# A change to a kernel

A Trainium2 kernel in Tile for eight cores. Each change is traced through the code before it is run; then its result is given, and at the end why.

## The inputs

From the reference program:

~~~python
kernel_name = 'mk_flamingo_gated_d1_seqx_r4_ba3ac8'
~~~

The reference program's inputs, by name, type and shape, before any split over the cores:

~~~text
x: bfloat16 [32, 128, 512]
ctx_2048: bfloat16 [32, 128, 512]
g_xattn: bfloat16 [1]
g_ffn: bfloat16 [1]
L0_xattn_Wq: bfloat16 [128, 128]
L0_xattn_bq: bfloat16 [128]
L0_xattn_Wk: bfloat16 [128, 128]
L0_xattn_bk: bfloat16 [128]
L0_xattn_Wv: bfloat16 [128, 128]
L0_xattn_bv: bfloat16 [128]
L0_ffn_rms_weight: bfloat16 [512]
L0_ffn_router_w: bfloat16 [512, 8]
L0_ffn_w_gate: bfloat16 [8, 512, 256]
L0_ffn_w_up: bfloat16 [8, 512, 256]
L0_ffn_w_down: bfloat16 [8, 256, 512]
L0_ffn_sw_gate: bfloat16 [512, 256]
L0_ffn_sw_up: bfloat16 [512, 256]
L0_ffn_sw_down: bfloat16 [256, 512]
~~~

## The kernel

This version passes the check below.

~~~python
import numpy as np
import ml_dtypes
import concourse.tile as tile
from concourse import mybir
A = mybir.AluOpType
AF = mybir.ActivationFunctionType
BF = mybir.dt.bfloat16
F32 = mybir.dt.float32
I32 = mybir.dt.int32
U32 = mybir.dt.uint32
ET = mybir.EngineType
AX = mybir.AxisListType
NB = 4
NE = 8
T = 64
BOUND = 64.0 * 4.0
def input_shard_spec():
    eight = ("core_a", "core_b", "hbm")
    return {"x": (eight, None, None), "ctx_2048": (eight, None, None)}
class Op:
    __slots__ = ("eng", "dur", "deps", "fn", "prio", "acq", "rel", "end", "start", "n", "lag", "use")
class Sched:
    HOP, SELF = 0.2, 0.1
    def __init__(self, res):
        self.t = dict(PE=8.8, ACT=8.8, DVE=8.8, POOL=8.8)
        self.free = {k: [0.0] * n for k, n in res.items()}
        self.held = {}
        self.ops, self.last = [], {}
    def op(self, eng, dur, deps, fn, prio, acq=None, rel=None, lag=0.0, use=None):
        o = Op()
        o.use = use
        o.eng, o.dur, o.fn, o.prio, o.acq, o.rel, o.lag = eng, dur, fn, prio, acq, rel, lag
        o.deps = [d for d in deps if d is not None]
        o.end = o.start = None
        o.n = len(self.ops)
        self.ops.append(o)
        return o
    def load(self, t):
        o = Op()
        o.eng, o.end = "DMA", t
        return o
    def est(self, o):
        t = 0.0
        for d in o.deps:
            if d.end is None:
                return None
            t = max(t, d.end + (self.SELF if d.eng == o.eng else self.HOP))
        if o.acq is not None and o.acq not in self.held:
            f = [x for x in self.free[o.acq[0]] if x is not None]
            if not f:
                return None
            t = max(t, min(f) + self.HOP)
        return t + o.lag
    def run(self):
        todo = list(self.ops)
        while todo:
            best = {}
            for o in todo:
                e = self.est(o)
                if e is not None:
                    engs = self.t if o.eng == "ALL" else (o.eng,)
                    at = max(e, max(self.t[k] for k in engs)) if o.eng != "ALL" else e
                    best.setdefault(o.eng, []).append((at, o))
            pick = None
            for eng, c in best.items():
                t0 = min(at for at, _ in c)
                now = max(t0, self.t[eng]) if eng != "ALL" else t0
                at, o = min(((at, o) for at, o in c if at <= now + 1e-6),
                            key=lambda z: ((z[1].prio(now) if callable(z[1].prio) else z[1].prio), z[1].n))
                if pick is None or at < pick[0]:
                    pick = (at, o)
            assert pick is not None, [(o.eng, o.n) for o in todo]
            at, o = pick
            todo.remove(o)
            r = None
            if o.acq is not None:
                if o.acq not in self.held:
                    fr = self.free[o.acq[0]]
                    i = min((x, i) for i, x in enumerate(fr) if x is not None)[1]
                    fr[i] = None
                    self.held[o.acq] = i
                r = self.held[o.acq]
            elif o.rel is not None or o.use is not None:
                r = self.held[o.rel if o.rel is not None else o.use]
            dur = o.dur * (1.5 if o.eng == "PE" and at < 30 else 1.0)
            o.start, o.end = at, at + dur
            o.fn(r)
            if o.rel is not None:
                self.free[o.rel[0]][self.held.pop(o.rel)] = o.end
            if o.eng == "ALL":
                for k in self.t:
                    self.t[k] = max(self.t[k], at) + 0.3
            else:
                self.t[o.eng] = o.end
                self.last[o.eng] = o
def _consts():
    p = np.arange(128)
    ident = np.eye(128, dtype=np.float32)
    ipad = np.zeros((128, 2, 4, 32), np.float32)
    for g in range(2):
        for j in range(4):
            for d in range(16):
                ipad[64 * g + 16 * j + d, g, j, d] = 1.0
    ones = np.ones((128, 128), np.float32)
    blk = (p[:, None] // 32 == np.arange(4)[None, :]).astype(np.float32)
    aug = (p % 32 == 16).astype(np.float32)[:, None]
    iota = np.tile(np.arange(8, dtype=np.float32)[None, :], (128, 1))
    return np.concatenate([ident, ipad.reshape(128, 256), ones, blk, aug, iota], axis=1)
def kernel(tc, ins, outs):
    nc = tc.nc
    out = outs[0]
    x, ctx = ins["x"], ins["ctx_2048"]
    ctab = _consts()
    NCONST = ctab.shape[1]
    table = nc.inline_tensor(ctab.astype(ml_dtypes.bfloat16))
    from contextlib import ExitStack
    with ExitStack() as es:
        cp = es.enter_context(tc.sbuf_pool(name="const", bufs=1))
        wk = es.enter_context(tc.sbuf_pool(name="work", bufs=2))
        pp = es.enter_context(tc.psum_pool(name="psum", bufs=1))
        Sb = [pp.tile([128, 2, 512], F32, name=f"S{i}") for i in range(2)]
        Ob = pp.tile([128, 4, 4, 17], F32, name="O")
        Gb = [pp.tile([128, 512], F32, name=f"G{i}") for i in range(2)]
        Db = pp.tile([128, 512], F32, name="D")
        def ctile(shape, dt, name):
            return cp.tile(shape, dt, name=name)
        cst = ctile([128, NCONST], BF, "cst")
        xs = [ctile([128, 512], BF, f"xs{b}") for b in range(NB)]
        cs = [ctile([128, 512], BF, f"cs{b}") for b in range(NB)]
        wqkv = [ctile([128, 128], BF, f"w{n}") for n in "qkv"]
        bqk = ctile([128, 2], BF, "bqk")
        bv = ctile([128, 1], BF, "bv")
        gts = ctile([128, 2], BF, "gts")
        rmsw = ctile([128, 4], BF, "rmsw")
        rw = ctile([128, 4, NE], BF, "rw")
        dma = nc.sync.dma_start
        with nc.allow_non_contiguous_dma("small vectors"):
            dma(out=xs[0][:], in_=x[0])
            dma(out=cst[:], in_=table[:, :])
            dma(out=wqkv[1][:], in_=ins["L0_xattn_Wk"][:, :])
            dma(out=cs[0][:], in_=ctx[0])
            dma(out=wqkv[0][:], in_=ins["L0_xattn_Wq"][:, :])
            for i, n in enumerate("qk"):
                dma(out=bqk[:, i:i + 1], in_=ins[f"L0_xattn_b{n}"][:].unsqueeze(1))
            dma(out=wqkv[2][:], in_=ins["L0_xattn_Wv"][:, :])
            dma(out=xs[1][:], in_=x[1])
            dma(out=cs[1][:], in_=ctx[1])
            dma(out=gts[:, 0:1], in_=ins["g_xattn"][:].partition_broadcast(128))
            dma(out=gts[:, 1:2], in_=ins["g_ffn"][:].partition_broadcast(128))
            dma(out=bv[:], in_=ins["L0_xattn_bv"][:].unsqueeze(1))
            dma(out=rmsw[:], in_=ins["L0_ffn_rms_weight"][:].rearrange("(k p) -> p k", p=128))
            dma(out=rw[:], in_=ins["L0_ffn_router_w"][:, :].rearrange("(k p) e -> p k e", p=128))
        for b in range(2, NB):
            dma(out=xs[b][:], in_=x[b])
            dma(out=cs[b][:], in_=ctx[b])
        wg, wu, wd = [None] * 9, [None] * 9, [None] * 9
        order = [8] + list(range(8))
        for e in order:
            wg[e] = ctile([128, 4, 256], BF, f"wg{e}")
            wu[e] = ctile([128, 4, 256], BF, f"wu{e}")
            wd[e] = ctile([128, 2, 512], BF, f"wd{e}")
            sg = ins["L0_ffn_sw_gate"][:, :] if e == 8 else ins["L0_ffn_w_gate"][e]
            su = ins["L0_ffn_sw_up"][:, :] if e == 8 else ins["L0_ffn_w_up"][e]
            sd = ins["L0_ffn_sw_down"][:, :] if e == 8 else ins["L0_ffn_w_down"][e]
            dma(out=wg[e][:], in_=sg.rearrange("(k p) f -> p k f", p=128))
            dma(out=wu[e][:], in_=su.rearrange("(k p) f -> p k f", p=128))
            dma(out=wd[e][:], in_=sd.rearrange("(k p) f -> p k f", p=128))
        ident = cst[:, 0:128]
        ipad = cst[:, 128:384].rearrange("p (g c) -> p g c", g=2)
        ones = cst[:, 384:512]
        blk = cst[:, 512:516]
        augc = cst[:, 516:517]
        iota8 = cst[:, 517:525]
        mhalf = ctile([128, 1], F32, "mhalf")
        warm = ctile([128, 1], F32, "warm")
        nc.vector.memset(mhalf[:], -0.5)
        nc.scalar.activation(warm[:], mhalf[:], AF.Exp)
        xn = [ctile([128, 512], BF, f"xn{b}") for b in range(NB)]
        qT = [ctile([128, 2, 512], BF, f"qT{b}") for b in range(NB)]
        kT = [ctile([128, 2, 512], BF, f"kT{b}") for b in range(NB)]
        va = [ctile([128, 4, 8, 17], BF, f"va{b}") for b in range(NB)]
        x1 = [ctile([128, 512], F32, f"x1_{b}") for b in range(NB)]
        On = [ctile([128, 4, 128], BF, f"On{b}") for b in range(NB)]
        hn = [ctile([128, 512], BF, f"hn{b}") for b in range(NB)]
        hT = [ctile([128, 4, 128], BF, f"hT{b}") for b in range(NB)]
        wde = [ctile([128, NE], BF, f"wde{b}") for b in range(NB)]
        aT = [ctile([128, 9, 2, 128], BF, f"aT{b}") for b in range(NB)]
        qkmax = ctile([128, 2, NB, 2], F32, "qkmax")
        wqT = ctile([128, 2, 128], BF, "wqT")
        wkT = ctile([128, 2, 128], BF, "wkT")
        wvT = ctile([128, 128], BF, "wvT")
        qkb = ctile([128, 4], F32, "qkb")
        gt = ctile([128, 2], F32, "gt")
        gbv = ctile([128, 1], F32, "gbv")
        augf = ctile([128, 1], F32, "augf")
        blkf = ctile([128, 4], F32, "blkf")
        sch = Sched(dict(S=2, G=2, D=1, O=1, P=8, a0=8))
        op = sch.op
        L = {}
        for i, n in enumerate(["x0", "cst", "wk", "c0", "wq", "bqk", "bqk", "wv", "x1", "c1", "gts", "gts", "bv", "rmsw", "rw", "x2", "c2", "x3", "c3"]):
            L[n] = sch.load(10.9 + 0.4 * i)
        for i, e in enumerate(order):
            for j, n in enumerate(("wg", "wu", "wd")):
                L[n, e] = sch.load(18.5 + 0.72 * (3 * i + j))
        nop = lambda r: None
        mm = nc.tensor.matmul
        V = nc.vector
        small = lambda shape, tag, dt=F32, bufs=2: wk.tile(shape, dt, tag=tag, name=tag, bufs=bufs)
        S0 = 0.5
        def w_mm(wt, i, ncol):
            rhs = cst[:, 128:384] if ncol == 256 else ident
            o1 = op("PE", 0.13, [L["cst"], L["w" + "qkv"[i]]], lambda r: mm(Gb[r][:, 0:ncol], lhsT=wqkv[i][:], rhs=rhs, start=True, stop=True), S0, acq=("G", "w", i))
            dst = wt[:].rearrange("p a b -> p (a b)") if ncol == 256 else wt[:]
            return op("ACT", 0.27, [o1], lambda r: nc.scalar.copy(dst, Gb[r][:, 0:ncol]), S0, rel=("G", "w", i))
        wk_ok = w_mm(wkT, 1, 256)
        wq_ok = w_mm(wqT, 0, 256)
        def qkb_mm(r):
            for i in range(2):
                for g in range(2):
                    mm(Db[:, 2 * i + g:2 * i + g + 1], lhsT=ipad[:, g, :], rhs=bqk[:, i:i + 1], start=True, stop=True)
        def qkb_fin(r):
            V.tensor_copy(augf[:], augc)
            V.tensor_copy(blkf[:], blk)
            V.tensor_copy(qkb[:], Db[:, 0:4])
            V.tensor_scalar(qkb[:, 2:4], qkb[:, 2:4], augf[:, 0:1], None, op0=A.add)
        o = op("PE", 0.1, [L["cst"], L["bqk"]], qkb_mm, S0, acq=("D", "b"))
        qkb_ok = op("DVE", 0.5, [o], qkb_fin, S0, rel=("D", "b"))
        wv_ok = w_mm(wvT, 2, 128)
        o = op("ACT", 0.1, [L["gts"]], lambda r: nc.scalar.activation(gt[:], gts[:], AF.Tanh), 1.5)
        gt_ok = op("DVE", 0.1, [o, L["bv"]], lambda r: V.tensor_scalar(gbv[:], bv[:], gt[:, 0:1], None, op0=A.mult), 1.5)
        def blank(b, prio):
            def f(r):
                nc.gpsimd.memset(va[b][:, :, :, 16:17], 1.0)
                nc.gpsimd.memset(On[b][:], 0.0)
            def f2(r):
                for t in (hn, hT, wde):
                    nc.gpsimd.memset(t[b][:], 0.0)
            o = op("POOL", 0.6, [L["x%d" % b]], f, prio)
            return op("POOL", 0.9, [o], f2, prio + 3)
        def prep(b, prio, act):
            z = {}
            def f1(r):
                z["st"], z["mv"], z["ve"], z["rs"] = small([128, 6], "st1"), small([128, 2], "mv1"), small([128, 1], "ve1"), small([128, 1], "rs1")
                V.bn_stats(z["st"][:], xs[b][:])
            o = op("DVE", 0.6, [L["x%d" % b]], f1, prio)
            o = op("DVE", 0.08, [o], lambda r: V.bn_aggr(z["mv"][:], z["st"][:]), prio)
            o = op("DVE", 0.07, [o], lambda r: V.tensor_scalar(z["ve"][:], z["mv"][:, 1:2], 1e-5, None, op0=A.add), prio)
            o = op("POOL", 0.5, [o], lambda r: nc.gpsimd.tensor_tensor(z["rs"][:], z["ve"][:], mhalf[:], A.pow), 0)
            xn_ok = op("DVE", 0.33, [o], lambda r: V.tensor_scalar(xn[b][:], xs[b][:], z["mv"][:, 0:1], z["rs"][:, 0:1], op0=A.subtract, op1=A.mult), prio)
            z["blank"] = blank(b, prio)
            ok = {}
            def proj(which, g, on_act):
                wt, src, dst, c0 = (wqT, xn[b], qT[b], 0) if which == "q" else (wkT, cs[b], kT[b], 2)
                dep = [wq_ok, xn_ok] if which == "q" else [wk_ok, L["c%d" % b]]
                key = ("G", "p", b, which, g)
                o = op("PE", 0.27, dep, lambda r: mm(Gb[r][:], lhsT=wt[:, g, :], rhs=src[:], start=True, stop=True), prio, acq=key)
                bias = qkb[:, c0 + g:c0 + g + 1]
                if on_act:
                    ok[which, g] = op("ACT", 0.57, [o, qkb_ok], lambda r: nc.scalar.activation(dst[:, g, :], Gb[r][:], AF.Identity, bias=bias), prio, rel=key)
                else:
                    ok[which, g] = op("DVE", 0.66, [o, qkb_ok], lambda r: V.tensor_scalar(dst[:, g, :], Gb[r][:], bias, None, op0=A.add), prio, rel=key)
            proj("k", 0, act)
            proj("q", 0, act)
            proj("k", 1, False)
            proj("q", 1, False)
            key = ("G", "p", b, "v")
            def fv_(r):
                for kc in range(4):
                    mm(Gb[r][:, kc * 128:kc * 128 + 128], lhsT=cs[b][:, kc * 128:kc * 128 + 128], rhs=wvT[:], start=True, stop=True)
            o = op("PE", 0.27, [wv_ok, L["c%d" % b]], fv_, prio, acq=key)
            ok["v"] = op("DVE", 0.6, [o, z["blank"]], lambda r: V.tensor_copy(va[b][:, :, :, 0:16], Gb[r][:].rearrange("p (k h d) -> p k h d", k=4, h=8)), prio, rel=key)
            def am(i, t):
                return lambda r: V.tensor_reduce(out=qkmax[:, i, b, :], in_=t[:], axis=AX.X, op=A.max, apply_absolute_value=True)
            ok["mx"] = [op("DVE", 1.14, [ok["k", 0], ok["k", 1]], am(1, kT[b]), prio),
                        op("DVE", 1.14, [ok["q", 0], ok["q", 1]], am(0, qT[b]), prio)]
            return ok
        flags = {}
        def bound(b, deps, prio):
            prod, bm = ctile([128, 2], F32, f"prod{b}"), ctile([1, 1], F32, f"bm{b}")
            flag = ctile([1, 1], I32, f"flag{b}")
            flags[b] = flag
            key = ("G", "bd", b)
            def f2(r):
                for j in range(4):
                    mm(Gb[r][0:1, j * 2:j * 2 + 2], lhsT=blkf[:, j:j + 1], rhs=prod[:], start=True, stop=True)
            o = op("DVE", 0.08, deps, lambda r: V.tensor_tensor(prod[:], qkmax[:, 0, b, :], qkmax[:, 1, b, :], A.mult), prio)
            o = op("PE", 0.15, [o, qkb_ok], f2, prio, acq=key)
            o = op("DVE", 0.08, [o], lambda r: V.tensor_reduce(out=bm[:], in_=Gb[r][0:1, 0:8], axis=AX.X, op=A.max), prio, rel=key)
            return op("DVE", 0.08, [o], lambda r: V.tensor_scalar(flag[:], bm[:], BOUND, None, op0=A.is_gt), prio)
        def true_max(b):
            mx = small([128, 2, 4, 4], "mx")
            for g in range(2):
                for qc in range(4):
                    for j in range(4):
                        ps = Sb[j % 2][:, (j // 2) % 2, :]
                        mm(ps, lhsT=qT[b][32 * j:32 * j + 32, g, qc * 128:qc * 128 + 128], rhs=kT[b][32 * j:32 * j + 32, g, :], start=True, stop=True)
                        V.reduce_max(mx[:, g, qc, j:j + 1], ps, axis=AX.X)
            for g in range(2):
                ps = Sb[0][:, g, :]
                for qc in range(4):
                    nm = small([128, 4, 32], "nm", BF)
                    V.memset(nm[:], 0.0)
                    V.tensor_scalar(nm[:, :, 16:17], mx[:, g, qc, :].unsqueeze(2), -1.0, None, op0=A.mult)
                    mm(ps[:, qc * 128:qc * 128 + 128], lhsT=nm[:].rearrange("p a b -> p (a b)"), rhs=ident, start=True, stop=True)
                V.tensor_tensor(qT[b][:, g, :], qT[b][:, g, :], ps, A.add)
        Pt = {}
        scored = {}
        def score_mm(h, s):
            u, r, hh = h // 8, h // 2 % 4, h % 2
            b, g = divmod(u, 2)
            for i in range(2):
                j = 2 * hh + i
                mm(Sb[s][:, i, :], lhsT=kT[b][32 * j:32 * j + 32, g, r * 128:r * 128 + 128], rhs=qT[b][32 * j:32 * j + 32, g, :], start=True, stop=True)
        def exp_(h, s):
            nc.scalar.activation(Pt[h][:], Sb[s][:], AF.Exp, scale=0.25)
        def guard(bs):
            def f(r):
                fvs = [nc.values_load(flags[b][0:1, 0:1], min_val=0, max_val=1) for b in bs]
                for b, fv in zip(bs, fvs):
                    with tc.If(fv > 0):
                        true_max(b)
                        if b == 0:
                            for h in sorted(scored, key=lambda h: h not in Pt):
                                score_mm(h, scored[h])
                                if h in Pt:
                                    exp_(h, scored[h])
            return f
        preps = {0: prep(0, 0.9, True)}
        flag_ok = {0: bound(0, preps[0]["mx"], 0.2)}
        guards = {0: op("ALL", 0.0, [flag_ok[0]], guard([0]), 0, lag=0.4)}
        for b in range(1, NB):
            preps[b] = prep(b, 3.0 if b == 1 else 5.0 + b, False)
            flag_ok[b] = bound(b, preps[b]["mx"], 3.0)
        exps, avs, on_ok = {}, {}, {}
        def ffn_waits(now):
            return any(o.end is None and o.prio >= 4 and o.eng == "PE" and (lambda e: e is not None and e <= now)(sch.est(o)) for o in bulk)
        bulk = []
        def score_prio(now):
            s = sch.free["S"]
            ok = [x for x in s if x is not None]
            pair = len(ok) == 2 and max(ok) + sch.HOP <= now
            lastS = getattr(sch.last.get("PE"), "prio", None) is score_prio
            if pair or lastS or sch.t["ACT"] < now + 0.25 or not ffn_waits(now):
                return 0.5
            return 9.0
        for h in range(64):
            u, r, hh = h // 8, h // 2 % 4, h % 2
            b, g = divmod(u, 2)
            if h == 16:
                guards[1] = op("ALL", 0.0, [flag_ok[1], exps[13]], guard([1]), 0, lag=0.1)
            if h == 32:
                guards[2] = guards[3] = op("ALL", 0.0, [flag_ok[2], flag_ok[3], exps[29]], guard([2, 3]), 0, lag=0.1)
            def f_s(r_, h=h):
                if guards[0].end is None:
                    scored[h] = r_
                score_mm(h, r_)
            def f_e(r_, h=h):
                Pt[h] = small([128, 2, 512], "P", BF, bufs=8)
                exp_(h, r_)
            def f_a(r_, h=h, u=u, r=r, hh=hh, b=b, g=g):
                P = Pt.pop(h)
                for i in range(2):
                    j = 2 * hh + i
                    for qc in range(4):
                        first = h % 8 == 0 and i == 0 and qc == 0
                        last = h % 8 == 7 and i == 1 and qc == 3
                        mm(Ob[:, qc, j, :], lhsT=P[:, i, qc * 128:qc * 128 + 128], rhs=va[b][:, r, 4 * g + j, :], start=first, stop=last, skip_group_check=True)
            pk = preps[b]
            o = op("PE", 0.30, [pk["k", g], pk["q", g], exps.get(h - 2)] + ([guards[b]] if b else []), f_s, score_prio, acq=("S", h))
            o2 = op("POOL", 0.0, [], nop, 0) if False else None
            exps[h] = op("ACT", 0.91, [o], f_e, 1.0, rel=("S", h))
            prev = avs.get(h - 1)
            avs[h] = op("PE", 0.21, [exps[h], pk["v"], guards[0], prev if h % 8 else None, avs.get(h - 8)], f_a, 1.0, acq=("O", u))
            if h % 8 == 7:
                rc = {}
                def f_r(r_, rc=rc):
                    rc["t"] = small([128, 4, 4], "rc")
                    V.reciprocal(rc["t"][:], Ob[:, :, :, 16])
                def f_n(r_, rc=rc, b=b, g=g):
                    V.tensor_tensor(On[b][:, :, 64 * g:64 * g + 64].rearrange("p q (h d) -> p q h d", h=4), Ob[:, :, :, 0:16],
                                    rc["t"][:].unsqueeze(3).to_broadcast([128, 4, 4, 16]), A.mult)
                o = op("DVE", 0.17, [avs[h]], f_r, 0.5)
                on_ok[u] = op("DVE", 0.34, [o], f_n, 0.5, rel=("O", u))
        a_ok, x1_ok = {}, {}
        def unit(u):
            b, g = divmod(u, 2)
            rs_ = slice(64 * g, 64 * g + 64)
            tk = rs_
            c = 0.6 + 0.01 * u
            z = {}
            key = ("G", "t1", u)
            def f_t1(r):
                for qc in range(4):
                    mm(Gb[r][:, qc * 128:qc * 128 + 128], lhsT=On[b][:, qc, :], rhs=ident, start=True, stop=True)
            def f_x1(r):
                V.scalar_tensor_tensor(x1[b][rs_, :], Gb[r][rs_, :], gt[rs_, 0:1], xs[b][rs_, :], op0=A.mult, op1=A.add)
            def f_bn(r):
                z["st"], z["mv"], z["ve"], z["rs"] = small([128, 6], "st2"), small([128, 2], "mv2"), small([128, 1], "ve2"), small([128, 1], "rs2")
                V.bn_stats(z["st"][rs_, :], x1[b][rs_, :])
            o = op("PE", 0.27, [on_ok[u], gt_ok], f_t1, c, acq=key)
            x_ok = op("DVE", 0.66, [o], f_x1, c, rel=key)
            o = op("DVE", 0.6, [x_ok], f_bn, c)
            o = op("DVE", 0.08, [o], lambda r: V.bn_aggr(z["mv"][rs_, :], z["st"][rs_, :]), c)
            o = op("DVE", 0.07, [o], lambda r: V.tensor_scalar(z["ve"][rs_, :], z["mv"][rs_, 1:2], 1.0 + 1e-6, 1e-11, op0=A.mult, op1=A.add), c)
            o = op("POOL", 0.5, [o], lambda r: nc.gpsimd.tensor_tensor(z["rs"][rs_, :], z["ve"][rs_, :], mhalf[rs_, :], A.pow), 0)
            h_ok = op("DVE", 0.45, [o, preps[b]["v"]], lambda r: V.tensor_scalar(hn[b][rs_, :], x1[b][rs_, :], z["mv"][rs_, 0:1], z["rs"][rs_, 0:1], op0=A.subtract, op1=A.mult), c)
            if g == 1:
                x1_ok[b] = op("DVE", 0.33, [h_ok], lambda r: V.tensor_scalar(x1[b][:], x1[b][:], gbv[:, 0:1], None, op0=A.add), 8)
            key2 = ("G", "t2", u)
            def f_t2(r):
                for kc in range(4):
                    mm(Gb[r][:, kc * 64:kc * 64 + 64], lhsT=hn[b][:, kc * 128:kc * 128 + 128], rhs=ident[:, tk], start=True, stop=True)
            def f_hT(r):
                V.tensor_tensor(hT[b][:, :, tk], Gb[r][:, 0:256].rearrange("p (k t) -> p k t", k=4), rmsw[:].unsqueeze(2).to_broadcast([128, 4, 64]), A.mult)
            o = op("PE", 0.14, [h_ok], f_t2, c, acq=key2)
            hT_ok = op("DVE", 0.34, [o, L["rmsw"]], f_hT, c, rel=key2)
            key3 = ("G", "lg", u)
            def f_lg(r):
                for kc in range(4):
                    mm(Gb[r][:, 0:8], lhsT=hT[b][:, kc, :], rhs=rw[:, kc, :], start=(kc == 0), stop=(kc == 3))
            def f_m8(r):
                for n, w, dt in (("m8", 8, F32), ("ix", 8, U32), ("ixf", 8, F32), ("d", 4, F32), ("oh", 8, F32)):
                    z[n] = small([128, w], n, dt)
                V.max(z["m8"][rs_, :], Gb[r][rs_, 0:8])
            o = op("PE", 0.1, [hT_ok, L["rw"]], f_lg, c, acq=key3)
            m_ok = op("DVE", 0.08, [o], f_m8, c, use=key3)
            i_ok = op("DVE", 0.08, [m_ok], lambda r: V.max_index(z["ix"][rs_, :], z["m8"][rs_, :], Gb[r][rs_, 0:8]), c, rel=key3)
            o = op("DVE", 0.07, [m_ok], lambda r: V.tensor_tensor(z["d"][rs_, 0:1], z["m8"][rs_, 0:1], z["m8"][rs_, 1:2], A.subtract), c)
            o = op("ACT", 0.1, [o], lambda r: nc.scalar.activation(z["d"][rs_, 1:2], z["d"][rs_, 0:1], AF.Tanh, scale=0.5), 0)
            i_ok = op("DVE", 0.07, [i_ok], lambda r: V.tensor_copy(z["ixf"][rs_, 0:2], z["ix"][rs_, 0:2]), c)
            o1 = op("DVE", 0.07, [o], lambda r: V.tensor_scalar(z["d"][rs_, 2:3], z["d"][rs_, 1:2], 0.25, 0.25, op0=A.mult, op1=A.add), c)
            o2 = op("DVE", 0.07, [o], lambda r: V.tensor_scalar(z["d"][rs_, 3:4], z["d"][rs_, 1:2], -0.25, 0.25, op0=A.mult, op1=A.add), c)
            def f_oh(r):
                V.tensor_scalar(z["oh"][rs_, :], iota8[rs_, :], z["ixf"][rs_, 0:1], z["d"][rs_, 2:3], op0=A.is_equal, op1=A.mult)
            def f_oh2(r):
                z["oh2"] = small([128, 8], "oh2")
                V.tensor_scalar(z["oh2"][rs_, :], iota8[rs_, :], z["ixf"][rs_, 1:2], z["d"][rs_, 3:4], op0=A.is_equal, op1=A.mult)
            o1 = op("DVE", 0.13, [o1, i_ok], f_oh, c)
            o2 = op("DVE", 0.13, [o2, i_ok], f_oh2, c)
            o = op("DVE", 0.07, [o1, o2], lambda r: V.tensor_tensor(wde[b][rs_, :], z["oh"][rs_, :], z["oh2"][rs_, :], A.add), c)
            def f_D(r):
                z["D"] = small([128, NE, T], "Dg", BF)
                nc.gpsimd.tensor_tensor(z["D"][:], ident[:, tk].unsqueeze(1).to_broadcast([128, NE, T]), wde[b][:].unsqueeze(2).to_broadcast([128, NE, T]), A.mult)
            o = op("POOL", 1.0, [o], f_D, 0.5)
            key4 = ("G", "wb", u)
            o = op("PE", 0.27, [o], lambda r: mm(Gb[r][:], lhsT=ones, rhs=z["D"][:].rearrange("p e t -> p (e t)"), start=True, stop=True), c, acq=key4)
            def f_wb(r):
                z["wb"] = small([128, NE, T], "wb", BF, bufs=3)
                nc.scalar.copy(z["wb"][:].rearrange("p e t -> p (e t)"), Gb[r][:])
            wb_ok = op("ACT", 0.57, [o], f_wb, 0.5, rel=key4)
            for es_ in ([8], [0, 1], [2, 3], [4, 5], [6, 7]):
                n = len(es_)
                key = ("G", "gu", u, es_[0])
                y = {}
                def f_gu(r, es_=es_):
                    G = Gb[r][:].rearrange("p (w e f t) -> p w e f t", w=2, e=2, f=2)
                    for ei, e in enumerate(es_):
                        for wi, w in enumerate((wg[e], wu[e])):
                            for fc in range(2):
                                for kc in range(4):
                                    mm(G[:, wi, ei, fc, :], lhsT=w[:, kc, fc * 128:fc * 128 + 128], rhs=hT[b][:, kc, tk], start=(kc == 0), stop=(kc == 3))
                gs = lambda r, i, n=n: Gb[r][:, 256 * i:256 * i + 128 * n]
                f2 = lambda t, n=n: t[:, 0:n].rearrange("p e f t -> p (e f t)")
                def f_th(r, y=y, gs=gs, f2=f2):
                    y["th"] = small([128, 2, 2, T], "th", BF, bufs=3)
                    nc.scalar.activation(f2(y["th"]), gs(r, 0), AF.Tanh, scale=0.5)
                def f_s(r, y=y, gs=gs, f2=f2):
                    y["s"] = small([128, 2, 2, T], "s", BF, bufs=3)
                    V.scalar_tensor_tensor(f2(y["s"]), f2(y["th"]), 1.0, gs(r, 0), op0=A.add, op1=A.mult)
                p = 4.0 + 0.02 * u
                o = op("PE", 0.53 * n, [hT_ok] + [L[w, e] for e in es_ for w in ("wg", "wu")], f_gu, p, acq=key)
                bulk.append(o)
                o = op("ACT", 0.26 if n == 2 else 0.16, [o], f_th, 0.5, use=key)
                o = op("DVE", 0.34 if n == 2 else 0.2, [o], f_s, 0.55, use=key)
                if es_[0] == 8:
                    def f_a8(r, y=y, gs=gs):
                        V.scalar_tensor_tensor(aT[b][:, 8, :, tk], y["s"][:, 0], 0.5, gs(r, 1).rearrange("p (f t) -> p f t", f=2), op0=A.mult, op1=A.mult)
                    a_ok[u, 8] = op("DVE", 0.2, [o], f_a8, 0.55, rel=key)
                else:
                    def f_a0(r, y=y, gs=gs, f2=f2):
                        y["a0"] = small([128, 2, 2, T], "a0", BF, bufs=8)
                        V.tensor_tensor(f2(y["a0"]), f2(y["s"]), gs(r, 1), A.mult)
                    def f_w(r, y=y, e0=es_[0]):
                        nc.gpsimd.tensor_tensor(aT[b][:, e0:e0 + 2, :, tk], y["a0"][:], z["wb"][:, e0:e0 + 2, :].unsqueeze(2).to_broadcast([128, 2, 2, T]), A.mult)
                    o = op("DVE", 0.34, [o], f_a0, 0.55, rel=key)
                    o = op("POOL", 0.63, [o, wb_ok], f_w, 1.0)
                    for e in es_:
                        a_ok[u, e] = o
        def finish(b, Dn, c0, n):
            ob = small([128, n], f"ob{n}", BF)
            every = small([128, 8, n], f"every{n}", BF)
            V.scalar_tensor_tensor(ob[:], Dn, gt[:, 1:2], x1[b][:, c0:c0 + n], op0=A.mult, op1=A.add)
            return ob, every
        def send(b, ob, every, c0, n):
            with tc.collective(replica_groups=[list(range(8))], shared_outs=[every[:]], sems=1) as cc:
                (recv,) = cc.sems
                inc = cc.remote_dma_broadcast_einops(every[:], ob[:], remote_sem=recv, repeat="R p f -> S p R f")
                cc.wait_inc(recv, inc, acquire=[every[:]])
            nc.sync.dma_start(out=out[:, :, c0:c0 + n].rearrange("(r j) c l -> j c r l", j=NB)[b], in_=every[:])
        def batch_down(b):
            halves = ((0, 512),) if b < NB - 1 else ((0, 256), (256, 256))
            for hi, (c0, n) in enumerate(halves):
                key = ("D" if hi == 0 else "G", "dn", b, hi)
                cnt = [0]
                ds = []
                for e in order:
                    def f(r, e=e, c0=c0, n=n, cnt=cnt, key=key):
                        D = Db if key[0] == "D" else Gb[r]
                        for fc in range(2):
                            mm(D[:, 0:n], lhsT=aT[b][:, e, fc, :], rhs=wd[e][:, fc, c0:c0 + n], start=(cnt[0] == 0), stop=(cnt[0] == 17))
                            cnt[0] += 1
                    o = op("PE", 0.53 * n / 512, [a_ok[2 * b, e], a_ok[2 * b + 1, e], L["wd", e]], f, 4.0 + 0.02 * (2 * b + 1) + 0.01 + 0.001 * hi, acq=key)
                    bulk.append(o)
                    ds.append(o)
                z = {}
                def f_fin(r, z=z, c0=c0, n=n, key=key):
                    z["ob"], z["ev"] = finish(b, (Db if key[0] == "D" else Gb[r])[:, 0:n], c0, n)
                def f_send(r, z=z, c0=c0, n=n):
                    send(b, z["ob"], z["ev"], c0, n)
                o = op("DVE", 0.66 * n / 512, ds + [x1_ok[b]], f_fin, 0.5, rel=key)
                op("POOL", 0.1, [o], f_send, 2.0)
        for u in range(8):
            unit(u)
            if u % 2 == 1:
                batch_down(u // 2)
        with tc.manual_schedule(engines={ET.PE, ET.Activation, ET.DVE, ET.Pool}):
            sch.run()
        for o in sch.ops:
            assert o.end is not None
        print("MODEL", {k: round(v, 1) for k, v in sch.t.items()}, [(u, round(exps[8 * u].start, 1)) for u in range(8)], [round(guards[b].start, 1) for b in range(4)])
~~~

## The check

Each version is built for the chip and then run in the instruction-level simulator with its race detector on. The run must end, and the outputs must be finite and agree with the reference within bounds. A version can fail by a data race, a semaphore race, a deadlock, NaN or inf, wrong values, a read of memory that it has not written, or a refusal by the build. The simulator fills memory that was never written with NaN and refuses most reads of bytes that still belong to an earlier tile. Tile gives a tile its slot at its first write; tiles of one tag take their slots in the order in which the code first writes them, while other ready work may be reordered; a deadlock over slots is found when the kernel is built. The race detector takes semaphore waits and drains, with what follows from them, as order. Queue order serves between TensorE's matmuls and transposes, except in the row-tile case below; on another engine it does not order a compute instruction's write after an earlier compute instruction's read, whatever the distance. It also counts as data races, when nothing orders them, two engines on one PSUM bank and 32-partition quadrant, reads included; two matmuls from different row tiles of one tiling mode into one bank and quadrant; and two Pool instructions in which different Q7 cores both read or both write the same 16 partitions, the cores being counted from each operand's start partition. A wait on an engine's compute instruction covers its earlier compute instructions. Most reads of SBUF or PSUM bytes last written under another tensor's name are refused, padding included.

## Change 1, to the kernel above

~~~diff
--- before.py
+++ after.py
@@ -237,12 +237,13 @@
                     nc.gpsimd.memset(t[b][:], 0.0)
             o = op("POOL", 0.6, [L["x%d" % b]], f, prio)
             return op("POOL", 0.9, [o], f2, prio + 3)
+        after = [None]
         def prep(b, prio, act):
             z = {}
             def f1(r):
                 z["st"], z["mv"], z["ve"], z["rs"] = small([128, 6], "st1"), small([128, 2], "mv1"), small([128, 1], "ve1"), small([128, 1], "rs1")
                 V.bn_stats(z["st"][:], xs[b][:])
-            o = op("DVE", 0.6, [L["x%d" % b]], f1, prio)
+            o = op("DVE", 0.6, [L["x%d" % b], after[-1]], f1, prio)
             o = op("DVE", 0.08, [o], lambda r: V.bn_aggr(z["mv"][:], z["st"][:]), prio)
             o = op("DVE", 0.07, [o], lambda r: V.tensor_scalar(z["ve"][:], z["mv"][:, 1:2], 1e-5, None, op0=A.add), prio)
             o = op("POOL", 0.5, [o], lambda r: nc.gpsimd.tensor_tensor(z["rs"][:], z["ve"][:], mhalf[:], A.pow), 0)
@@ -251,7 +252,7 @@
             ok = {}
             def proj(which, g, on_act):
                 wt, src, dst, c0 = (wqT, xn[b], qT[b], 0) if which == "q" else (wkT, cs[b], kT[b], 2)
-                dep = [wq_ok, xn_ok] if which == "q" else [wk_ok, L["c%d" % b]]
+                dep = [wq_ok, xn_ok] if which == "q" else [wk_ok, L["c%d" % b], after[-1]]
                 key = ("G", "p", b, which, g)
                 o = op("PE", 0.27, dep, lambda r: mm(Gb[r][:], lhsT=wt[:, g, :], rhs=src[:], start=True, stop=True), prio, acq=key)
                 bias = qkb[:, c0 + g:c0 + g + 1]
@@ -267,7 +268,7 @@
             def fv_(r):
                 for kc in range(4):
                     mm(Gb[r][:, kc * 128:kc * 128 + 128], lhsT=cs[b][:, kc * 128:kc * 128 + 128], rhs=wvT[:], start=True, stop=True)
-            o = op("PE", 0.27, [wv_ok, L["c%d" % b]], fv_, prio, acq=key)
+            o = op("PE", 0.27, [wv_ok, L["c%d" % b], after[-1]], fv_, prio, acq=key)
             ok["v"] = op("DVE", 0.6, [o, z["blank"]], lambda r: V.tensor_copy(va[b][:, :, :, 0:16], Gb[r][:].rearrange("p (k h d) -> p k h d", k=4, h=8)), prio, rel=key)
             def am(i, t):
                 return lambda r: V.tensor_reduce(out=qkmax[:, i, b, :], in_=t[:], axis=AX.X, op=A.max, apply_absolute_value=True)
@@ -329,8 +330,7 @@
         flag_ok = {0: bound(0, preps[0]["mx"], 0.2)}
         guards = {0: op("ALL", 0.0, [flag_ok[0]], guard([0]), 0, lag=0.4)}
         for b in range(1, NB):
-            preps[b] = prep(b, 3.0 if b == 1 else 5.0 + b, False)
-            flag_ok[b] = bound(b, preps[b]["mx"], 3.0)
+            preps[b] = None
         exps, avs, on_ok = {}, {}, {}
         def ffn_waits(now):
             return any(o.end is None and o.prio >= 4 and o.eng == "PE" and (lambda e: e is not None and e <= now)(sch.est(o)) for o in bulk)
@@ -346,10 +346,14 @@
         for h in range(64):
             u, r, hh = h // 8, h // 2 % 4, h % 2
             b, g = divmod(u, 2)
-            if h == 16:
-                guards[1] = op("ALL", 0.0, [flag_ok[1], exps[13]], guard([1]), 0, lag=0.1)
-            if h == 32:
-                guards[2] = guards[3] = op("ALL", 0.0, [flag_ok[2], flag_ok[3], exps[29]], guard([2, 3]), 0, lag=0.1)
+            if h in (0, 10, 24):
+                nb = {0: 1, 10: 2, 24: 3}[h]
+                after.append(exps.get(h - 1))
+                preps[nb] = prep(nb, 3.0, False)
+                flag_ok[nb] = bound(nb, preps[nb]["mx"], 2.0)
+                after.pop()
+            if h in (16, 32, 48):
+                guards[b] = op("ALL", 0.0, [flag_ok[b], exps[h - 3]], guard([b]), 0, lag=0.1)
             def f_s(r_, h=h):
                 if guards[0].end is None:
                     scored[h] = r_
~~~

### Trace

1. The hunks, in order.
- `after = [None]`: a Python list of extra dependencies; no buffer.
- `f1` op (bn_stats): adds `after[-1]`; tags st1, mv1, ve1, rs1, two slots each.
- `proj`: adds `after[-1]` to the k matmul; writes Gb (two banks).
- `fv_`: the same for the v matmul into Gb.
- Old loop: `preps[b] = None` for b=1..3; preps and bounds are no longer built there.
- Head loop: at h=0, 10, 24 it builds prep and bound for 1, 2, 3 at priorities 3.0 and 2.0. Guards now come at h=16, 32, 48, one batch each. Touched, among others: Gb, qT, kT, va, qkmax, flag, and Sb inside the `If`.

2. Is any name used before it is filled? Trip h=0: `exps.get(-1)` is None, appended, and `op` drops it with `if d is not None`. `prep(1)` and `bound(1)` run at once, then the list is popped. Trip h=10: the dependency is exps[9], which exists since h=9. Trip h=24: exps[23] exists. All `after[-1]` reads happen inside the `prep` call, before `after.pop()`, so closures run later do not read the list. `pk = preps[b]` is first needed for b=1 at h=16 (filled at 0), b=2 at 32 (filled at 10), b=3 at 48 (filled at 24). `unit` runs after the loop, so `preps[b]["v"]` is never a subscript of None.

3. Guards. At h=16 b=1, at h=32 b=2, at h=48 b=3; `guards[b]` is set before the line `([guards[b]] if b else [])` of the same trip. The dependencies are flag_ok[b] and exps[13], exps[29], exps[45]. The final print reads guards[0..3]; all exist. The flags come one per `values_load` from `flags[b]`, which `bound(b)` set when built. All key lookups are met.

4. Can the host scheduler run in a circle? Prep 2 needs exps[9]; exps[9] belongs to b=0 and needs prep 0 and S slots. Prep 3 needs exps[23]; those need guards[1], hence flag_ok[1], hence prep 1, which has no gate. exps[32] needs guards[2], hence prep 2. exps[48] needs prep 3. No edge points from an early head to a later prep, so `assert pick is not None` is not reached this way.

5. Slots in `free["G"]`: each prep key is acquired by a PE op and released by one DVE op (for batch 0's k0 and q0, one ACT op) that needs qkb_ok, or `z["blank"]` for v. Neither needs a second G bank. `bound` acquires on f2 and releases on the reduce, which has only that dependency. The long holder is `("G","dn",3,1)`, which holds one bank for 18 matmuls; its e-steps need aT pieces that use the other bank. Prep 3 is over by then, because exps[48] waits for guards[3] and avs[48] waits for `pk["v"]`. No hold-and-wait appears.

6. Tags st1, mv1, ve1, rs1 have two slots for four preps. Could a third tile be first written before an older one is last read? Prep 0's last reader is xn, ahead of the q projection and so of score 0. Prep 2 starts after exps[9], so prep 0 is gone and only preps 1 and 2 may overlap. Prep 3 starts after exps[23], which needs guards[1], flag_ok[1] and the q maximum of prep 1, after its xn. At most two are live; the gating is tighter than before.

7. Zeroing. `f2` in `blank` clears hn, hT and wde, and `h_ok` waits only for `preps[b]["v"]`, which waits for `f`, not `f2`. Would a late `f2` wipe a real hn? `blank` got no `after` edge: its dependency is `L["x%d" % b]`, modelled at about 18 µs at the latest. Its priority is now 3.0 and 6.0, against 7 and 10, or 8 and 11, for batches 2 and 3. The Pool queue is nearly empty that early, while unit(4) and unit(6) need attention heads up to 39 and 55. So the clear precedes the write, and Tile tracks the overlap in emission order.

8. Does late prep data reach its readers? score_mm for b needs `pk["k", g]`, `pk["q", g]` and guards[b]; avs need `pk["v"]`. The guard's `true_max` rewrites qT[b]; flag_ok[b] follows both maxima, so qkmax is read from the unshifted qT. qT, kT and va are separate per batch with one slot, so moving the write later collides with no earlier user.

9. Sb under the guard. `true_max(b)` writes both S tiles, and for b>0 nothing reissues scores already held there: scores 46 and 47 can be pending at guards[3], as 14 and 15 at guards[1]. That loses scores only if the branch is taken. BOUND and the per-batch flag arithmetic are unchanged; the printed lines do not give the input values. Previously guards[3] stood at h=32 with scores 30 and 31 exposed, so a taken branch would clobber pending heads there too. Nothing new becomes taken.

10. P has eight slots, and no acquire models them. Could exps run eight ahead of avs? Before guards[0] the avs wait on the guard. Prep 0 keeps 0.9 and bound 0 keeps 0.2, while competition from preps 2 and 3 shrinks, so guards[0] should not move appreciably later. For b=2 and 3, avs also wait for v; v is issued before the maxima at the same 3.0, with ops of two 1.14 µs reductions and the bound between it and the first score. A lag of eight heads (over 7 µs) is unlikely.

11. wb has three slots: the order is safe if unit u+3's wb is not written before unit u's last `f_w` is emitted. Prep 2 and 3 now fall inside the FFN phase at 3.0, ahead of gate/up at 4.0+. Each takes five G holds, plus one for the bound, about 1.4 µs of PE and 6.6 µs of DVE. That delays FFN by some microseconds. `score_prio` yields 9.0 while FFN work waits and ACT is fed, and attention itself now waits for the later guards, so the lag is held near its old size. A three-unit lag cannot be computed exactly here, but is not indicated. Dg, m8 and most of the unit's other two-slot tags drain along one chain at priority 0.6+0.01u, older unit first.

12. Engine legality and PSUM: no new instruction is created. k0 and q0 already used DVE for b>0. Gb reuse is ordered by Tile per bank. The open Db and Ob groups lie in other banks than G and S, and a prep matmul with start=True clears only its own G bank.

13. Weighing: names, dependency cycles and slot counts close. The riskiest access is the later use of st1..rs1 and Gb amid the FFN; the first is closed by `after.append(exps.get(h - 1))` with guards[b], the second by the acquire and release keys. The residual risk is a slot deadlock on wb or P from shifted timing. The forecast is a pass.

Verdict before the run: it passes the check (chance of passing: 82 in 100).

### Result

The version deadlocked.

~~~text
concourse.bass_interp.DeadlockException: Deadlock detected!
Tile wb_2311 (needed by I-2312, InstTensorCopy from kernel.py::453) is waiting for a slot of tag 'wb' (without tag= or offset=, a tile's tag is its name) of pool 'work' (bufs=3); all of that tag's slots are held by wb_1507, wb_1920, wb_2173.
If the tiles on a line above must be live at the same time, raise bufs= for their tag or give some of them another tag.
Core 0, ins I-2325, InstActivation from kernel.py::316 deadlocked waiting for instruction I-2312, InstTensorCopy from kernel.py::453 to start in instruction I-2325
Core 0, ins I-2335, InstMatmult from kernel.py::465 deadlocked waiting for instruction I-2312, InstTensorCopy from kernel.py::453 to complete in instruction I-2335
Core 0, ins I-2336, InstMatmult from kernel.py::465 deadlocked waiting for instruction I-2312, InstTensorCopy from kernel.py::453 to complete in instruction I-2336
Core 0, ins I-2336, InstMatmult from kernel.py::465 deadlocked waiting for instruction I-2335, InstMatmult from kernel.py::465 to start in instruction I-2336
Core 0, ins I-2337, InstMatmult from kernel.py::465 deadlocked waiting for instruction I-2336, InstMatmult from kernel.py::465 to start in instruction I-2337
Core 0, ins I-2339, InstMatmult from kernel.py::465 deadlocked waiting for instruction I-233
~~~

## Trying a fix

Steps 11 and 13 name it: wb_2311, written by I-2312, needs a fourth slot of tag wb while wb_1507, wb_1920 and wb_2173 hold all bufs=3. The host model has no wb resource, so f_wb outruns gate/up work. One slot for each of eight units removes the dependence on timing.

~~~diff
--- before.py
+++ after.py
@@ -450,5 +450,5 @@
             o = op("PE", 0.27, [o], lambda r: mm(Gb[r][:], lhsT=ones, rhs=z["D"][:].rearrange("p e t -> p (e t)"), start=True, stop=True), c, acq=key4)
             def f_wb(r):
-                z["wb"] = small([128, NE, T], "wb", BF, bufs=3)
+                z["wb"] = small([128, NE, T], "wb", BF, bufs=8)
                 nc.scalar.copy(z["wb"][:].rearrange("p e t -> p (e t)"), Gb[r][:])
             wb_ok = op("ACT", 0.57, [o], f_wb, 0.5, rel=key4)
~~~

unit runs eight times and writes one wb tile each time, so with eight slots no write of that tag can wait. Each tile takes 1024 bytes per partition; the five added ones bring the total to roughly 195,000 bytes, below the usable 208 KiB. The host schedule is unchanged. The remaining risk is a later deadlock over P or a0 that this one hid; th and s stay bounded by the two G banks. Chance of passing: 86 in 100.

The patched version passed the check.

The run confirms that eight wb slots let the build finish and the check pass; the patched version was not run on a chip. The patch cures the wb fault: no wb slot is reused, no order is added, and every part of the change stays. It gives up 5120 bytes per partition. "removes the dependence on timing" holds for wb alone: P, Dg and a0 still reuse slots that `Sched` does not model.

## Why change 1 failed

A fixed engine order must fit the slots of each rotating tag: a tile's slot comes free only after its last reader, here the unit's four `f_w` products, which need that unit's gate/up matmuls. The code and the message give this rule. Before the change only timing protected wb, with preps 2 and 3 ranked below gate/up at 7 and 8. No run separates the new priorities from the new gates and guards, so which of them shifted the order is inferred. The build stops while the instructions are being ordered, so nothing reaches a chip.

The trace in hindsight. Step 11 reached the right tag and condition, then left it: "A three-unit lag cannot be computed exactly here, but is not indicated." It took `score_prio` as the brake, yet that function returns 0.5 when the last PE op was a score, when a pair of S slots is free, or when ACT is nearly starved.

It also said "attention itself now waits for the later guards". That holds only for heads from 48 on, since `guards[3]` moved from h=32 to h=48. For heads 32 to 47 the guard is looser: `guards[2]` no longer waits for `flag_ok[3]`.

Step 13's "slot counts close" contradicts steps 10 and 11, which left P and wb open. The printed code showed the danger: no `acq` for wb, priorities 0.5 and `c` against `p`, and preps now at 3.0 above gate/up. Step 5 checked only the G banks and so could not exclude it.

Step 7 is wrong that `preps[b]["v"]` waits for `f`, not `f2`: `blank` returns the op of `f2`, so the clear precedes `h_ok` by a dependency and not merely by timing. This did not bear on the failure.

Step 9's pending scores under a taken guard for b above 0 remain in the patched version; no run shown reports that branch.

To carry over. When a change moves priorities or dependencies in a host-side scheduler that fixes engine order, list each rotating tag that the scheduler does not acquire, and check how many newer tiles can be written before the op that frees the oldest is placed.
